# A change to a kernel

A Trainium2 kernel in raw Bass. Each change is traced through the code before it is run; then its result is given, and at the end why.

## The inputs

The reference program's inputs, by name, type and shape:

~~~text
x: float32 [16, 128, 256]
ctx_1024: float32 [16, 128, 256]
g_xattn: float32 [1]
g_ffn: float32 [1]
L0_xattn_ln_g: float32 [256]
L0_xattn_ln_b: float32 [256]
L0_xattn_cln_g: float32 [256]
L0_xattn_cln_b: float32 [256]
L0_xattn_Wq: float32 [256, 1024]
L0_xattn_Wkv: float32 [256, 128]
L0_xattn_Wo: float32 [1024, 256]
L0_xattn_Wff1: float32 [256, 2048]
L0_xattn_Wff2: float32 [1024, 256]
L0_ffn_gate_w: float32 [8, 256]
L0_ffn_up_w: float32 [8, 256, 256]
L0_ffn_up_b: float32 [8, 256]
L0_ffn_down_w: float32 [8, 256, 256]
L0_ffn_down_b: float32 [8, 256]
L0_ffn_sh_up_w: float32 [256, 256]
L0_ffn_sh_up_b: float32 [256]
L0_ffn_sh_down_w: float32 [256, 256]
L0_ffn_sh_down_b: float32 [256]
~~~

## The kernel

This version passes the check below. Parts that the changes do not touch are left out, as marked.

~~~python
from contextlib import ExitStack
import numpy as np
import concourse.bass as bass
from concourse import mybir
F32 = mybir.dt.float32
F32R = mybir.dt.float32r
I32 = mybir.dt.int32
ALU = mybir.AluOpType
ACT = mybir.ActivationFunctionType
AX = mybir.AxisListType
P = 128
NB, D = 16, 256
H, DH = 16, 64
FF = 1024
NE, HID = 8, 256
KT = D // P
NG = NB // 2
GT = 2 * P
NU = 8
# ... lines 20 to 31 left out
def mix_index(name, g, first, last):
    if g is None:
        return MIX_PRO.index(name)
    if first:
        return len(MIX_PRO) + MIX_FIRST.index(name)
    base = len(MIX_PRO) + len(MIX_FIRST) - len(MIX_MID)
    return g * len(MIX_MID) + (base + (MIX_LAST if last else MIX_MID).index(name))
# ... lines 39 to 44 left out
CHUNKS_A = ["wkv", "wq0", "wq1", "ff1_0", "ff2_0", "wo_0", "ff1_1", "ff1_2", "ff2_1", "wo_1", "ff1_3"]
# ... lines 46 to 49 left out
NCA = len(CHUNKS_A)
NPOS = NE + 1
# ... lines 52 to 54 left out
NTS = NB - 2
NCH = 2 * NTS
TILES = NCH + NE - 1
WINDOW = 4
NWIN = (TILES + 1) // WINDOW
# ... lines 60 to 68 left out
def program(nc, x, ctx_in, g_xattn, g_ffn, ln_g, ln_b, cln_g, cln_b, Wq, Wkv, Wo, Wff1, Wff2,
            gate_w, up_w, up_b, down_w, down_b, sh_up_w, sh_up_b, sh_down_w, sh_down_b, out):
    stack = ExitStack()
    with stack:
# ... lines 73 to 87 left out
        ident = sb("ident", [P, P])
# ... lines 89 to 137 left out
        shared_brow, brow = acts[:, 0:D], acts[:, D:D + 2 * NE * D]
        ones, before = vv[0][:, 0, :], vv[0][:, 1, :]
# ... lines 140 to 151 left out
        pack = spare[0:1, 940:940 + NWIN]
        rows_g = spare[:, 0:4 * D].rearrange("p (s n) -> p s n", s=4)
        xg = kz
# ... lines 155 to 160 left out
        norm_rows = nc.dram_tensor("norm_rows", (NTS * P, D), F32).ap()
        slot_rows = nc.dram_tensor("slot_rows", (TILES * P, D), F32).ap()
# ... lines 163 to 169 stand in the diff
        x_in = [sem(f"x_in{g}") for g in range(NG)]
        ctx_loaded = sem("ctx_loaded")
# ... lines 172 to 174 left out
        chunk_split_done = [sem(f"chunk_split_done{n}") for n in range(NCA)]
        ring_hi_done = sem("ring_hi_done")
        ring_ready = sem("ring_ready")
# ... lines 178 to 184 left out
        mix_filled = sem("mix_filled")
# ... lines 186 to 198 left out
        exp_done = sem("exp_done")
# ... lines 200 to 203 left out
        pT_ready = sem("pT_ready")
        pv_filled = sem("pv_filled")
        oh_done = sem("oh_done")
        o_ready = sem("o_ready")
        wo_done = sem("wo_done")
# ... lines 209 to 212 left out
        ff2_done = sem("ff2_done")
        x1_done = sem("x1_done")
# ... lines 215 to 222 left out
        shared_zeroed = sem("shared_zeroed")
        shared_brow_in = sem("shared_brow_in")
        brow_zeroed = sem("brow_zeroed")
# ... lines 226 to 234 left out
        gathered = [sem(f"gathered{i}") for i in range(4)]
        gT_filled = sem("gT_filled")
        xgh_done = sem("xgh_done")
        xg_ready = sem("xg_ready")
        tile_up_filled = sem("tile_up_filled")
# ... lines 240 to 256 left out
        def buffer(n):
            if n < NCA:
                i = n % NSTAGE
                return (stage[:, i, :] if i < 2 else spare[:, (i - 2) * 1024:(i - 1) * 1024]), i
            i = (n - NCA) % 4
# ... lines 262 to 268 stand in the diff
                    step(i * WINDOW + (2 + j), (2 + j) % 4, (i, j))
            for t in range(TILES - 1, TILES + 2):
                step(t, t % 4, None)
        def runs(t):
            return not isinstance(t, int) or 0 <= t < TILES
        def back(n):
            if n < 24:
                return xmT_t[:, n // 6, (n % 6) * D:(n % 6 + 1) * D].bitcast(F32)
            return rows_g[:, n - 24, :]
        def chunk_split(n):
            c, (src, _) = CHUNKS_A[n], buffer(n)
            i = int(c[-1])
            if c.startswith("wq"):
                return src, wq[0][:, i, :], wq[1][:, i, :]
            if c.startswith("ff1"):
                w = [t.rearrange("p k (h n) -> p (k h) n", h=2)[:, :, 256 * i:256 * i + 256] for t in wf1]
                return src.rearrange("p (k n) -> p k n", k=4), w[0], w[1]
            w = [t[:, 4 * i:4 * i + 4, :] for t in (wf2 if c.startswith("ff2") else wo)]
            return src.rearrange("p (k n) -> p k n", k=4), w[0], w[1]
        def expert_split(c):
            dst = shared if c == 0 else experts[:, (c - 1) * 2048:c * 2048].rearrange("p (m k n) -> p m k n", m=4, k=KT)
            return buffer(NCA + c)[0].rearrange("p (m k n) -> p m k n", m=2, k=KT), dst
        def chunk_loads(n):
# ... lines 292 to 303 left out
            if name.startswith("ff1"):
                src = Wff1.rearrange("(k p) (h n) -> p k h n", p=P, h=2)[:, :, :, 256 * i:256 * i + 256]
                dst = s.rearrange("p (k h n) -> p k h n", k=KT, h=2)
# ... lines 307 to 311 left out
        def landed(eng, n):
            eng.wait_ge(stage_full[buffer(n)[1]], stage_value(n))
        def split(eng, n):
            eng.wait_ge(chunk_split_done[n] if n < NCA else ring_ready, 1 if n < NCA else n - NCA + 1)
        def halves(bank_ap, two):
            return bank_ap[:, :].rearrange("p (a n) -> p a n", a=two)
        @block.sync
        def _(sp):
# ... lines 320 to 327 left out
            def load_chunk(n):
# ... lines 329 to 332 left out
                for dst, src in chunk_loads(n):
                    sp.dma_start(dst, src).then_inc(stage_full[buf], 16)
# ... lines 335 to 357 left out
            sp.wait_ge(shared_zeroed, 1)
# ... lines 359 to 361 left out
            sp.wait_ge(pT_filled, NG * NU)
# ... lines 363 to 366 left out
            sp.wait_ge(brow_zeroed, 1)
# ... lines 368 to 383 left out
        def _(pool):
            pool.memset(ident[:, :], 0.0).then_inc(ident_done, 1)
            pool.wait_ge(ident_done, 1)
            pool.affine_select(out=ident[:, :], in_=ident[:, :], compare_op=ALU.not_equal, fill=1.0, base=0,
                               pattern=[[-1, P]], channel_multiplier=1).then_inc(ident_done, 1)
            pool.dma_start(dbrow[0:1, :], sh_down_b.rearrange("(a n) -> a n", a=1)).then_inc(dbrow_in, 16)
            pool.dma_start(dbrow[1:NPOS, :], down_b).then_inc(dbrow_in, 16)
# ... lines 391 to 393 left out
            def split_lo(n):
                src, hi, lo = chunk_split(n)
                pool.wait_ge(chunk_hi_done, n)
                pool.tensor_tensor(lo, src, hi.bitcast(F32), ALU.subtract).then_inc(chunk_split_done[n], 1)
            def transposed_lo(dst, count, ready):
# ... lines 399 to 404 stand in the diff
                    pool.wait_ge(rden_done, u + 1)
                    pool.tensor_tensor(pr[:, s % 2], pr[:, s % 2],
                                       rden[:, s % 2, :].unsqueeze(2).broadcast_to((P, 4, P)),
                                       ALU.mult).then_inc(probs_ready, 1)
                    pool.wait_ge(uh_done, u + 1)
                    pool.tensor_tensor(uT[1][:, s % 2, :], uf[:, :], uT[0][:, s % 2, :].bitcast(F32),
# ... lines 411 to 416 stand in the diff
                if not last:
                    transposed_lo(xnT, g * 2 + 4, xnT_ready)
# ... lines 419 to 422 left out
            with pool.Fori(1, NG - 1) as g:
                iteration(g)
            iteration(NG - 1, last=True)
            pool.wait_ge(xnT_ready, NG)
            pool.iota(iota_lo, [[1, P]], base=0, channel_multiplier=0, allow_small_or_imprecise_dtypes=True)
# ... lines 428 to 459 stand in the diff
                if t >= 4:
                    pool.wait_ge(gT_filled, t - 3)
                pool.indirect_dma_start(rows_g[:, t % 4, :], None, norm_rows[:, :],
                                        bass.IndirectOffsetOnAxis(ap=slot_token[:, t:t + 1], axis=0)
                                        ).then_inc(gathered[t % 4], 16)
            pool.wait_ge(gT_filled, TILES)
            for i in range(4):
                pool.wait_ge(y_stored[i], 16 * len(range(i, TILES, 4)))
# ... lines 468 to 475 left out
        def _(act):
# ... lines 477 to 485 left out
            def transposed_hi(name, g, first, last, dst):
                act.wait_ge(mix_freed, mix_index(name, g, first, last) + 1)
                act.activation(dst[:, :, :], tf[:, :, :], ACT.Copy).then_inc(tfh_done, 1)
            def keys_values_hi(g, first, last):
                b = mix_ps[mix_bank("K", g, first, last)]
                act.wait_ge(mix_filled, mix_index("K", g, first, last) + 1)
# ... lines 492 to 497 left out
                act.wait_ge(mix_filled, mix_index("V", g, first, last) + 1)
                act.activation(vv[0][:, :, :], halves(b, 2)[:, :, 0:P], ACT.Copy).then_inc(vh_done, 1)
            def queries_hi(pair, g, first, last):
                b = mix_ps[mix_bank(f"QP{pair}", g, first, last)]
                act.wait_ge(mix_filled, mix_index(f"QP{pair}", g, first, last) + 1)
                act.activation(q[0][:, 2 * pair:2 * pair + 2, :], halves(b, 2), ACT.Copy).then_inc(qh_done, 1)
            def attended_hi(u, very_first):
                act.wait_ge(pv_filled, u + 1)
                if not very_first:
                    act.wait_ge(wo_done, u)
# ... lines 508 to 512 left out
            def probs_hi(u, very_first):
                act.wait_ge(pT_filled, u + 1)
                if not very_first:
                    act.wait_ge(pv_filled, u)
                act.activation(pT[0][:, :], t_ps[:, :], ACT.Copy).then_inc(pTh_done, 1)
            def iteration(g, first=False, last=False):
                for s in range(NU + 2):
# ... lines 520 to 522 left out
                    if 1 <= s <= NU:
                        act.wait_ge(mix_freed, mix_index(f"FF{s - 1}", g, first, last) + 1)
                        if not (first and s < 3):
                            act.wait_ge(ff2_done, u - 2)
                        act.activation(uT[0][:, (s - 1) % 2, :], uf[:, :], ACT.Copy).then_inc(uh_done, 1)
                    if s < NU:
# ... lines 529 to 534 left out
                        done.then_inc(exp_done, 1)
# ... lines 536 to 542 left out
                    if 1 <= s <= NU:
                        probs_hi(u - 1, first and s == 1)
                    if s < NU:
                        b = mix_ps[mix_bank(f"FF{s}", g, first, last)]
                        act.wait_ge(mix_filled, mix_index(f"FF{s}", g, first, last) + 1)
# ... lines 548 to 553 stand in the diff
                        transposed_hi("TXx", g, first, last, xnT[0])
                        keys_values_hi(g, first, last)
# ... lines 556 to 561 stand in the diff
                act.activation(hi, src, ACT.Copy).then_inc(chunk_hi_done, 1)
            split_hi(1)
            split_hi(2)
# ... lines 565 to 571 left out
            with act.Fori(1, NG - 1) as g:
                iteration(g)
            iteration(NG - 1, last=True)
            def up_bias(pos):
                act.activation(bias[:, :, :], cols[:, :, bass.ds(pos + 4, 1)], ACT.Copy).then_inc(bias_done, 1)
            def hidden_hi(step, parity, pos, n):
                act.wait_ge(bias_done, pos + 1)
                for m in range(KT):
                    act.wait_ge(up_filled, step * KT + (m + 1))
                    if not (isinstance(step, int) and step == 0):
                        act.wait_ge(h_ready, step * KT + (m - KT + 1))
                    act.activation(hf[:, m, 0:n], up_ps[2 * parity + m][:, 0:n], ACT.Silu,
                                   bias=bias[:, m, :]).then_inc(silu_done, 1)
                    act.wait_ge(silu_done, step * KT + (m + 1))
                    if m == 0:
                        if isinstance(step, int):
                            if step >= 2:
                                act.wait_ge(dn_filled, USE_DOWN[step - 2] + 2 if step < 6 else USE_DENSE + step - 5)
                        else:
                            act.wait_ge(dn_filled, step + (USE_DENSE - 5))
# ... lines 592 to 627 stand in the diff
                if runs(t - 1):
                    act.wait_ge(hT_filled, t)
                    if not (isinstance(t, int) and t < 3):
                        act.wait_ge(tile_down_filled, t - 2)
                    act.activation(hsT[0][(c + 1) % 2][:, :, :], halves(bank[4 + (c + 1) % 2], 4)[:, 0:2, :], ACT.Copy
# ... lines 633 to 639 left out
            with act.Fori(0, NE // 2 - 1) as i:
# ... lines 641 to 644 left out
        def _(dve):
# ... lines 646 to 694 left out
            def transposed(name, g, first, last, gn):
# ... lines 696 to 699 left out
                dve.wait_ge(mix_filled, n + 1)
# ... lines 701 to 721 left out
            def queries_lo(pair, g, first, last, gn):
                b = mix_ps[mix_bank(f"QP{pair}", g, first, last)]
                dve.wait_ge(qh_done, gn * 4 + (pair + 1))
                dve.tensor_tensor(q[1][:, 2 * pair:2 * pair + 2, :], halves(b, 2),
                                  q[0][:, 2 * pair:2 * pair + 2, :].bitcast(F32), ALU.subtract).then_inc(mix_freed, 1)
            def early_lo(n):
                src, hi, lo = chunk_split(n)
                dve.wait_ge(chunk_hi_done, n)
                dve.tensor_tensor(lo, src, hi.bitcast(F32), ALU.subtract).then_inc(chunk_split_done[n], 1)
# ... lines 731 to 775 left out
            def attended_lo(u):
# ... lines 777 to 781 left out
                done.then_inc(o_ready, 1)
            def x1_split(g, b):
                at = bass.ds(g * GT, GT)
                dve.tensor_scalar(xmT[0][:, :, at], halves(b, KT), 1.0, None, ALU.mult).then_inc(xmh_done, 1)
                dve.wait_ge(xmh_done, g + 1)
                return dve.tensor_tensor(xmT[1][:, :, at], halves(b, KT), xmT[0][:, :, at].bitcast(F32), ALU.subtract)
            def iteration(g, first=False, last=False):
# ... lines 789 to 797 left out
                for s in range(NU + 2):
                    u = g * NU + s
                    if s < NU:
                        dve.wait_ge(scores_filled, u + 1)
                        if not (first and s < 2):
                            dve.wait_ge(exp_done, u - 1)
# ... lines 804 to 809 left out
                    if s == 0 and not first:
                        dve.wait_ge(x1_done, g)
# ... lines 812 to 821 left out
                    if s == 5 and not first:
                        dve.wait_ge(mix_filled, mix_index("X1T", g, first, last) + 1)
# ... lines 824 to 826 left out
                    if s == 7 and not first:
                        b = mix_ps[mix_bank("GL", g, first, last)]
                        dve.wait_ge(mix_filled, mix_index("GL", g, first, last) + 1)
                        dve.tensor_copy(lgT[:, bass.ds(g * GT - GT, GT)], b[0:NE, 0:GT]).then_inc(mix_freed, 1)
                    if s < NU:
                        dve.wait_ge(exp_done, u + 1)
# ... lines 833 to 836 left out
                    if 1 <= s <= NU:
                        dve.wait_ge(pTh_done, u)
                        dve.tensor_tensor(pT[1][:, :], t_ps[:, :], pT[0][:, :].bitcast(F32), ALU.subtract
                                          ).then_inc(pT_ready, 1)
                    small_step()
                    if s < NU:
# ... lines 843 to 849 left out
                        dve.scalar_tensor_tensor(uf[:, :], b[:, 0:GT], 0.5, u1[:, :], ALU.mult, ALU.mult
# ... lines 851 to 860 left out
                    if s == NU and not last:
                        transposed("TXx", g, first, last, g + 1)
                        keys_values_lo(g, first, last, g + 1)
# ... lines 864 to 869 stand in the diff
                                         ).then_inc(x1_done, 1)
            dve.wait_ge(gates_done, 1)
            iteration(0, first=True)
            for g in range(2, NG):
                dve.wait_ge(x_in[g], 16)
            with dve.Fori(1, NG - 1) as g:
                iteration(g)
            iteration(NG - 1, last=True)
# ... lines 878 to 883 left out
            def hidden_lo(step, parity, n):
                for m in range(KT):
                    dve.wait_ge(hh_done, step * KT + (m + 1))
                    dve.tensor_tensor(hh[:, parity, 1, m, 0:n], hf[:, m, 0:n], hh[:, parity, 0, m, 0:n].bitcast(F32),
                                      ALU.subtract).then_inc(h_ready, 1)
# ... lines 889 to 898 left out
            def add_shared(j):
                for half in range(2):
                    add_tiles(USE_DOWN[j] + half, USE_DOWN[j] + half, TPS * j + 2 * half, 0)
            def add_dense(e, parity):
                add_tiles(e + USE_DENSE, USE_DENSE + parity, NTS, e + 1)
            def gate_logits(t0, t1, b, count, filled, copied):
# ... lines 905 to 909 left out
                dve.tensor_tensor(gb[:, T, :], lg[:, T, :], per_tile(g1, t0, t1), ALU.subtract).then_inc(shifted_done, 1)
# ... lines 911 to 924 left out
            def gate_second(t0, t1):
                T = slice(t0, t1)
                link(dve.scalar_tensor_tensor(lg[:, T, :], oh1[:, T, :], -2.0, ga[:, T, :], ALU.mult, ALU.add))
                link(dve.tensor_reduce(g2[:, T], lg[:, T, :], AX.X, ALU.max))
                link(dve.tensor_tensor(gb[:, T, :], lg[:, T, :], per_tile(g2, t0, t1), ALU.is_equal))
                link(dve.tensor_tensor(gb[:, T, :], gb[:, T, :], rio[:, T, :], ALU.mult))
                link(dve.tensor_reduce(g3[:, T], gb[:, T, :], AX.X, ALU.max))
                link(dve.tensor_tensor(lg[:, T, :], rio[:, T, :], per_tile(g3, t0, t1), ALU.is_equal))
            def gate_weights(t0, t1):
                T = slice(t0, t1)
                link(dve.scalar_tensor_tensor(g3[:, T], g1[:, T], 1e-20, g2[:, T], ALU.add, ALU.add))
                link(dve.reciprocal(g3[:, T], g3[:, T]))
                link(dve.tensor_scalar(g3[:, T], g3[:, T], gates[:, 1:2], None, ALU.mult))
                dve.tensor_tensor(g1[:, T], g1[:, T], g3[:, T], ALU.mult)
                link(dve.tensor_tensor(g2[:, T], g2[:, T], g3[:, T], ALU.mult))
# ... lines 940 to 945 stand in the diff
                              lg[:, 0:NTS, :], ALU.add).then_inc(chosen_done, 1)
# ... lines 947 to 957 stand in the diff
            a8, b8, c8 = small[:, 0:NE], small[:, NE:2 * NE], small[:, 2 * NE:3 * NE]
            link(dve.tensor_scalar(a8.bitcast(I32), pos[:, NTS, :], P - 1.0, None, ALU.add))
# ... lines 960 to 967 left out
            link(dve.tensor_tensor(other, ends, c8, ALU.subtract))
            dve.scalar_tensor_tensor(rank[:, :, :], other.unsqueeze(1).broadcast_to((P, NTS, NE)), float(P),
                                     pos[:, 0:NTS, :], ALU.mult, ALU.add).then_inc(dn_freed, 1)
            dve.wait_ge(dn_freed, USE_RANK + 1)
            dve.tensor_tensor(slots8[:, 0:NTS, :], rank[:, :, :], oh1[:, 0:NTS, :], ALU.mult)
            link(dve.tensor_tensor(slots8[:, NTS:NCH, :], rank[:, :, :], lg[:, 0:NTS, :], ALU.mult))
# ... lines 974 to 980 left out
            def hots(w):
# ... lines 982 to 984 left out
                dve.tensor_tensor(hi_hot[w], eq, token.unsqueeze(2).broadcast_to((P, WAVE, TCOLS)), ALU.mult)
                dve.tensor_tensor(lo_hot, flo[:, w * WAVE:(w + 1) * WAVE].unsqueeze(2).broadcast_to((P, WAVE, P)),
                                  iota_lo.unsqueeze(1).broadcast_to((P, WAVE, P)), ALU.is_equal).then_inc(hot_done, 1)
            hots(0)
            hidden_lo(2, 0, ST)
# ... lines 990 to 997 stand in the diff
            link(dve.tensor_scalar(tile_expert, tile_expert, NE - 1.0, None, ALU.min))
            by_window = tile_expert.rearrange("p (w k) -> p w k", k=WINDOW)
            link(dve.tensor_copy(pack, by_window[:, 0:NWIN, 0]))
            for k in range(1, WINDOW + 2):
# ... lines 1002 to 1009 stand in the diff
            dve.wait_ge(bias_stored, 16 * 6)
            x1_split(NG - 1, dn_ps[USE_X1T % 4]).then_inc(dn_freed, 1)
            def last_gate(t):
                if t == 1:
                    dve.wait_ge(last_logits_filled, 1)
                    dve.tensor_copy(last_lgT, bank[6][0:NE, D:2 * D]).then_inc(last_logits_copied, 1)
                if t == 2:
                    gate_logits(NTS, NB, bank[7][:, D:], 2, (last_logits_filled, 2), (last_logits_copied, 2))
# ... lines 1018 to 1021 left out
                if t == 5:
                    gate_weights(NTS, NB)
                    dve.tensor_tensor(oh1[:, NTS:NB, :], oh1[:, NTS:NB, :], per_tile(g1, NTS, NB), ALU.mult)
                    link(dve.tensor_tensor(lg[:, NTS:NB, :], lg[:, NTS:NB, :], per_tile(g2, NTS, NB), ALU.mult))
# ... lines 1026 to 1035 stand in the diff
                                      hsT[0][(c + 1) % 2][:, :, :].bitcast(F32), ALU.subtract).then_inc(hT_ready, 1)
                if runs(t - 2):
                    dve.wait_ge(tile_down_filled, t - 1)
                    b = (c + 2) % 4
                    if isinstance(t, int):
                        if t >= 6:
                            dve.wait_ge(y_stored[b], 16 * ((t - 2) // 4))
                    else:
                        i, j = loop
                        dve.wait_ge(y_stored[b], i * 16)
                    dve.tensor_copy(ys[:, b, :], bank[6 + c % 2][:, 0:D]).then_inc(y_copied, 1)
                if loop is None:
# ... lines 1048 to 1052 left out
            def add_back(t, i=None):
                n = 2 * t
                for c in range(2):
                    if i is None:
                        dve.wait_ge(back_in[t % 3], 32 * (t // 3 + 1))
                        at, src, w = xs[:, t, :], back(n + c), (g1, g2)[c][:, t:t + 1]
                        dve.wait_ge(back_added, n + c) if n + c else None
                    else:
                        dve.wait_ge(back_in[t], i * 32 + 32)
                        at = xs[:, bass.ds(i * 3 + t, 1), :].rearrange("p a n -> p (a n)")
                        src = xmT_t[:, bass.ds(i, 1), (n + c) * D:(n + c + 1) * D].rearrange("p a n -> p (a n)").bitcast(F32)
                        w = (g1, g2)[c][:, bass.ds(i * 3 + t, 1)]
                        if n + c:
                            dve.wait_ge(back_added, i * 6 + (n + c))
                    dve.scalar_tensor_tensor(at, src, w, at, ALU.mult, ALU.add).then_inc(back_added, 1)
            hidden_lo(STEPS + 1, 1, GT)
            add_dense(0, 0)
            with dve.Fori(0, NE // 2 - 1) as i:
# ... lines 1071 to 1078 stand in the diff
        @block.tensor
        def _(pe):
            def matmul3(ps, wts, mov, first, last):
# ... lines 1082 to 1084 left out
            def mix(name, g, first, last):
                n = mix_index(name, g, first, last)
                if not (isinstance(n, int) and n < 3):
                    pe.wait_ge(mix_freed, n - 2)
                return mix_ps[mix_bank(name, g, first, last)]
            def transposes(b, tiles):
                for i in range(2):
                    for k in range(KT):
                        done = pe.transpose(b[:, k * GT + i * P:k * GT + (i + 1) * P], tiles[:, i, k * P:(k + 1) * P],
                                            ident[:, :])
                return done
            def norm_T(name, g, first, last, gn):
# ... lines 1097 to 1099 left out
                transposes(b, xn[:, 0:2] if isx else xn[:, 2:4]).then_inc(mix_filled, 1)
            def keys(g, first, last, gn):
# ... lines 1102 to 1105 left out
                done.then_inc(mix_filled, 1)
            def values(g, first, last, gn):
                b = mix("V", g, first, last)
                for i in range(2):
                    for k in range(KT):
                        done = matmul3(b[:, i * GT:(i + 1) * GT], [t[:, k, i * P:(i + 1) * P] for t in cnT],
                                       [w[:, k, :].unsqueeze(1).broadcast_to((P, 2, P)) for w in wv],
                                       k == 0, k == KT - 1)
                done.then_inc(mix_filled, 1)
            def queries(pair, g, first, last, gn):
                b = mix(f"QP{pair}", g, first, last)
                pe.wait_ge(xnT_ready, gn + 1)
                for i in range(2):
                    m = 2 * pair + i
                    for k in range(KT):
                        done = matmul3(b[:, i * GT:(i + 1) * GT], [w[:, k, m * P:(m + 1) * P] for w in wq],
                                       [t[:, k, :] for t in xnT], k == 0, k == KT - 1)
                done.then_inc(mix_filled, 1)
# ... lines 1124 to 1128 left out
            def attend(u, s, very_first):
                pe.wait_ge(pT_ready, u + 1)
                if not very_first:
                    pe.wait_ge(o_ready, u)
                matmul3(pv_ps[:, :], [t[:, s % 2, :] for t in vv], [t[:, :] for t in pT], True, True
                        ).then_inc(pv_filled, 1)
            def project(u, s, last_of_group):
                pe.wait_ge(o_ready, u + 1)
                b = s % 2
                for m in range(2):
                    done = matmul3(out_ps[:, b * D:(b + 1) * D], [t[:, m, :] for t in oT],
                                   [w[:, 2 * (s // 2) + m, :] for w in wo], False, last_of_group)
                done.then_inc(wo_done, 1)
            def iteration(g, first=False, last=False):
# ... lines 1143 to 1145 left out
                for s in range(NU + 2):
                    u = g * NU + s
                    if s < NU:
                        if not (first and s < 2):
                            pe.wait_ge(exp_done, u - 1)
# ... lines 1151 to 1154 left out
                        if s in (4, 6):
                            pe.wait_ge(mix_freed, mix_index(f"QP{s // 2}", g, first, last) + 1)
# ... lines 1157 to 1168 left out
                    if s == 5 and not first:
                        b = mix("X1T", g, first, last)
                        pe.wait_ge(x1norm_done, g)
                        transposes(b, xn[:, 0:2]).then_inc(mix_filled, 1)
                    if s == 6 and not last:
                        norm_T("TXc", g, first, last, g + 1)
                    if s == 7 and not first:
                        b = mix("GL", g, first, last)
                        pe.wait_ge(gw_done, 2)
                        pe.wait_ge(mix_freed, mix_index("X1T", g, first, last) + 1)
                        logits(b, g - 1).then_inc(mix_filled, 1)
                    if s < NU:
# ... lines 1181 to 1187 left out
                        done.then_inc(mix_filled, 1)
                    if s == NU and not last:
                        norm_T("TXx", g, first, last, g + 1)
                    if 1 <= s <= NU:
                        pe.wait_ge(probs_ready, u)
                        if not (first and s == 1):
                            pe.wait_ge(pT_ready, u - 1)
                        for h in range(4):
                            done = pe.transpose(t_ps[:, h * P:(h + 1) * P], pr[:, (s - 1) % 2, h, :], ident[:, :])
                        done.then_inc(pT_filled, 1)
                    if 2 <= s <= NU:
                        chunk([5, 9][(s - 2) // 4])
                        project(u - 2, s - 2, False)
                    if 1 <= s <= NU:
                        pe.wait_ge(u_ready, u)
                        chunk([4, 8][(s - 1) // 4])
                        if s == 1 and not first:
                            pe.wait_ge(x1_done, g)
# ... lines 1206 to 1208 left out
                                           [w[:, s - 1, :] for w in wf2], s == 1 and b == 0, False)
                        done.then_inc(ff2_done, 1)
# ... lines 1211 to 1220 stand in the diff
            for k in range(KT):
                done = pe.transpose(bank[0][:, k * NROW:(k + 1) * NROW], rows[:, k * P:(k + 1) * P],
                                    ident[0:NROW, 0:NROW])
# ... lines 1224 to 1229 left out
            values(None, False, False, 0)
            split(pe, 1)
            split(pe, 2)
            queries(0, None, False, False, 0)
            queries(1, None, False, False, 0)
            iteration(0, first=True)
            with pe.Fori(1, NG - 1) as g:
# ... lines 1237 to 1266 left out
            def expert_w(e):
                def w(m, k, at, n):
                    first = e * 2048 + ((m * KT + k) * HID + at)
                    return experts[:, first:first + n] if isinstance(e, int) else experts[:, bass.ds(first, n)]
# ... lines 1271 to 1277 left out
            def dense_up(e, parity):
                up(e + STEPS, parity, expert_w(e), NTS * P, GT)
# ... lines 1280 to 1301 stand in the diff
            pe.matmul(b[:, 0:n], before, chosen, start=True, stop=False, skip_group_check=True)
            for d in range(1, NTS + 1):
# ... lines 1304 to 1314 left out
            ids = bank[3]
# ... lines 1316 to 1320 left out
            pe.wait_ge(x1norm_done, NG)
            transposes(b, ct[:, :, :]).then_inc(dn_filled, 1)
            for n in range(NE):
                split(pe, NCA + 1 + n)
            pe.wait_ge(brow_in, 32)
            pe.wait_ge(sorted_done, 1)
            pe.wait_ge(dn_freed, USE_X1T + 1)
            experts_of = None
# ... lines 1329 to 1344 stand in the diff
                if runs(t):
                    e = (experts_of >> (SHIFT * (k + 2))) & (NE - 1)
                    b = bank[2 + c % 2][:, 0:HID]
                    pe.wait_ge(xg_ready, t + 1)
                    add_bias(b, e * D)
                    for kt in range(KT):
# ... lines 1351 to 1356 stand in the diff
                    for kt in range(KT):
                        done = pe.transpose(b[:, kt * P:(kt + 1) * P], hs[:, (c + 1) % 2, kt * P:(kt + 1) * P], ident[:, :])
                    done.then_inc(hT_filled, 1)
                if loop is None and t == 0:
                    logits(bank[6][:, D:], NG - 1).then_inc(last_logits_filled, 1)
                if loop is None and t == 1:
                    pe.wait_ge(last_logits_copied, 1)
                    for i in range(2):
                        done = pe.transpose(bank[7][:, D + i * NE:D + (i + 1) * NE], last_lgT[:, i * P:(i + 1) * P],
                                            ident[0:NE, 0:NE])
                    done.then_inc(last_logits_filled, 1)
                if runs(t - 2):
                    e = (experts_of >> (SHIFT * k)) & (NE - 1)
                    b = bank[6 + c % 2][:, 0:D]
# ... lines 1371 to 1383 left out
            pe.wait_ge(y_copied, TILES)
# ... lines 1385 to 1408 left out
~~~

## The check

Each version is built for the chip and then run in the instruction-level simulator with its race detector on. The run must end, and the outputs must be finite and agree with the reference within bounds. A version can fail by a data race, a semaphore race, a deadlock, NaN or inf, wrong values, a read of memory that it has not written, or a refusal by the build. The simulator fills memory that was never written with NaN and refuses most reads of bytes that still belong to an earlier tile.

## Change 1, to the kernel above

~~~diff
--- before.py
+++ after.py
@@ -163,7 +163,7 @@
         bias_rows = nc.dram_tensor("bias_rows", (2, 2 * NE + 1, D), F32).ap()
         bank = [stack.enter_context(nc.psum_tensor(f"bank{i}", [P, 512], F32)) for i in range(8)]
         sc_ps, t_ps, pv_ps, out_ps, mix_ps = bank[0:2], bank[2], bank[3], bank[4], bank[5:8]
-        up_ps, dn_ps = bank[0:4], bank[4:8]
+        up_ps, dn_ps = bank[0:4], [*bank[5:8], bank[4]]
         rows_in = sem("rows_in")
         gates_loaded = sem("gates_loaded")
         dbrow_in = sem("dbrow_in")
@@ -262,7 +262,7 @@
             return (stage[:, i, :] if i < 2 else pr.rearrange("p s h n -> p (s h n)") if i == 2
                     else spare[:, 1024:2048]), i
         def tile_loop(eng, step):
-            for t in range(-1, WINDOW + 2):
+            for t in range(-2, WINDOW + 2):
                 step(t, t % 4, None)
             with eng.Fori(1, (TILES - 3) // WINDOW) as i:
                 for j in range(WINDOW):
@@ -399,6 +399,12 @@
                 pool.wait_ge(tfh_done, count)
                 pool.tensor_tensor(dst[1][:, :, :], tf[:, :, :], dst[0][:, :, :].bitcast(F32), ALU.subtract
                                    ).then_inc(ready, 1)
+            def expert_lo(c):
+                src, dst = expert_split(c)
+                pool.wait_ge(ring_hi_done, c + 1)
+                for m in range(2):
+                    done = pool.tensor_tensor(dst[:, 2 * m + 1], src[:, m], dst[:, 2 * m].bitcast(F32), ALU.subtract)
+                done.then_inc(ring_ready, 1)
             def iteration(g, first=False, last=False):
                 for s in range(NU):
                     u = g * NU + s
@@ -411,6 +417,10 @@
                                        ALU.subtract).then_inc(u_ready, 1)
                     if s == 6 and not last:
                         transposed_lo(cnT, g * 2 + 3, cnT_ready)
+                    if s == 4 and last:
+                        pool.memset(shared_brow.bitcast(F32), 0.0).then_inc(shared_zeroed, 1)
+                    if s == 6 and last:
+                        expert_lo(0)
                     if first:
                         for n in CHUNK_SLOT.get(s, []):
                             split_lo(n)
@@ -428,32 +438,19 @@
             pool.iota(iota_tile, [[1, 40]], base=0, channel_multiplier=0, allow_small_or_imprecise_dtypes=True)
             pool.iota(token, [[P, NTS]], base=0, channel_multiplier=1, allow_small_or_imprecise_dtypes=True
                       ).then_inc(sort_consts, 1)
-            def split_expert(c):
-                src, dst = expert_split(c)
-                landed(pool, NCA + c)
-                if c < 2:
-                    for m in range(2):
-                        done = pool.tensor_scalar(dst[:, 2 * m], src[:, m], 1.0, None, ALU.mult)
-                    done.then_inc(ring_hi_done, 1)
-                pool.wait_ge(ring_hi_done, c + 1)
-                for m in range(2):
-                    done = pool.tensor_tensor(dst[:, 2 * m + 1], src[:, m], dst[:, 2 * m].bitcast(F32), ALU.subtract)
-                done.then_inc(ring_ready, 1)
-            pool.wait_ge(mix_filled, mix_index("QP3", NG - 1, False, True) + 1)
-            pool.memset(shared_brow.bitcast(F32), 0.0).then_inc(shared_zeroed, 1)
-            split_expert(0)
-            pool.wait_ge(mix_filled, mix_index("FF7", NG - 1, False, True) + 1)
-            split_expert(1)
-            pool.wait_ge(ff2_done, NG * NU)
-            pool.wait_ge(wo_done, NG * NU)
+            pool.wait_ge(pv_filled, NG * NU)
             pool.memset(ones.bitcast(F32), 1.0)
-            pool.memset(brow.bitcast(F32), 0.0).then_inc(brow_zeroed, 1)
             pool.memset(before.bitcast(F32), 1.0).then_inc(sort_consts, 1)
             pool.wait_ge(sort_consts, 2)
             pool.affine_select(out=before, in_=before.bitcast(F32), compare_op=ALU.is_gt, fill=0.0,
                                base=0, pattern=[[1, P]], channel_multiplier=-1).then_inc(sort_consts, 1)
-            for c in range(2, NPOS):
-                split_expert(c)
+            for c in range(1, 5):
+                expert_lo(c)
+            pool.wait_ge(ff2_done, NG * NU)
+            pool.wait_ge(wo_done, NG * NU)
+            pool.memset(brow.bitcast(F32), 0.0).then_inc(brow_zeroed, 1)
+            for c in range(5, NPOS):
+                expert_lo(c)
             pool.wait_ge(rows_stored, 16 * (NG - 1))
             pool.wait_ge(sorted_done, 1)
             for t in range(TILES):
@@ -548,6 +545,8 @@
                         if not (first and s == 0):
                             act.wait_ge(u1_done, u)
                         act.activation(th[:, :], b[:, GT:2 * GT], ACT.Tanh, scale=0.5).then_inc(tanh_done, 1)
+                    if s == 5 and last:
+                        expert_hi(0)
                     if s == 6 and not last:
                         transposed_hi("TXc", g, first, last, cnT[0])
                     if s == NU and not last:
@@ -556,6 +555,10 @@
                 if not last:
                     queries_hi(0, g, first, last)
                     queries_hi(1, g, first, last)
+            def expert_hi(c):
+                src, dst = expert_split(c)
+                landed(act, NCA + c)
+                act.activation(dst[:, 0::2], src, ACT.Copy).then_inc(ring_hi_done, 1)
             def split_hi(n):
                 src, hi, _ = chunk_split(n)
                 landed(act, n)
@@ -592,36 +595,30 @@
                     act.activation(hh[:, parity, 0, m, 0:n], hf[:, m, 0:n], ACT.Copy).then_inc(hh_done, 1)
             act.wait_ge(cols_done, 1)
             up_bias(0)
+            expert_hi(1)
+            expert_hi(2)
             act.wait_ge(shifted_done, 1)
             act.activation(ga[:, 0:NTS, :], gb[:, 0:NTS, :], ACT.Exp).then_inc(gexp_done, 1)
+            expert_hi(3)
             act.wait_ge(rows_stored, 16 * (NG - 1))
-            def expert_hi(c):
-                src, dst = expert_split(c)
-                landed(act, NCA + c)
-                act.activation(dst[:, 0::2], src, ACT.Copy).then_inc(ring_hi_done, 1)
             hidden_hi(0, 0, 0, ST)
             act.wait_ge(wo_done, NG * NU)
-            act.wait_ge(ring_hi_done, 2)
-            expert_hi(2)
-            expert_hi(3)
+            for c in (4, 5):
+                expert_hi(c)
             hidden_hi(1, 1, 0, ST)
-            for c in (4, 5, 6):
+            for c in (6, 7):
                 expert_hi(c)
             hidden_hi(2, 0, 0, ST)
-            for c in (7, 8):
-                expert_hi(c)
+            expert_hi(8)
             def tile_step(t, c, loop):
-                if runs(t + 1):
-                    act.wait_ge(gT_filled, t + 2)
-                    if not (isinstance(t, int) and t < 1):
-                        act.wait_ge(tile_up_filled, t)
-                    act.activation(xg[0][:, (c + 1) % 2], halves(bank[(c + 1) % 2], 4)[:, 0:2, :], ACT.Copy
-                                   ).then_inc(xgh_done, 1)
                 if runs(t):
                     act.wait_ge(tile_up_filled, t + 1)
                     if not (isinstance(t, int) and t < 2):
                         act.wait_ge(hT_filled, t - 1)
                     act.activation(hs[:, c % 2, :], bank[2 + c % 2][:, 0:HID], ACT.Silu).then_inc(tile_silu_done, 1)
+                if runs(t + 2):
+                    act.wait_ge(gT_filled, t + 3)
+                    act.activation(xg[0][:, c % 2], halves(bank[c % 2], 4)[:, 0:2, :], ACT.Copy).then_inc(xgh_done, 1)
                 if loop is None and t == 3:
                     act.wait_ge(shifted_done, 2)
                     act.activation(ga[:, NTS:NB, :], gb[:, NTS:NB, :], ACT.Exp).then_inc(gexp_done, 1)
@@ -864,6 +861,9 @@
                 if not last:
                     queries_lo(0, g, first, last, g + 1)
                     queries_lo(1, g, first, last, g + 1)
+                if not last:
+                    residual(g)
+            def residual(g):
                 dve.wait_ge(wo_done, g * NU + NU)
                 at = xs[:, bass.ds(g * 2, 2), :]
                 dve.scalar_tensor_tensor(at, halves(out_ps, 2), gates[:, 0:1], at, ALU.mult, ALU.add
@@ -940,6 +940,7 @@
             gate_logits(0, NTS, dn_ps[USE_LT], 1, (dn_filled, USE_LT + 1), (dn_freed, USE_LT + 1))
             gate_first(0, NTS, 1)
             hidden_lo(0, 0, ST)
+            residual(NG - 1)
             gate_second(0, NTS)
             dve.memset(chosen[:, NTS * NE:].bitcast(F32), 0.0)
             dve.tensor_tensor(chosen[:, 0:NTS * NE].rearrange("p (t e) -> p t e", e=NE), oh1[:, 0:NTS, :],
@@ -947,11 +948,11 @@
             hidden_lo(1, 1, ST)
             link(dve.memset(comb[:, 0, :], 1.0))
             link(dve.tensor_scalar(comb[:, 0, :], comb[:, 0, :], gates[:, 1:2], None, ALU.mult))
-            add_shared(0)
             def last_norm(steps):
                 for k in steps:
                     norm_step(NG + 1, k, 4, 6, None, None, NG - 1, (x1norm_done, NG - 1))
             last_norm(range(0, 6))
+            add_shared(0)
             dve.wait_ge(dn_filled, USE_RANK + 1)
             dve.wait_ge(sort_consts, 3)
             pos = dn_ps[USE_RANK % 4][:, 0:(NTS + 1) * NE].rearrange("p (t e) -> p t e", e=NE)
@@ -990,8 +991,6 @@
             add_shared(1)
             dve.wait_ge(wave_used, 1)
             hots(1)
-            add_shared(2)
-            gate_weights(0, NTS)
             link(dve.tensor_tensor(tile_cmp, iota_tile[0:1, :].unsqueeze(2).broadcast_to((1, 40, NE)),
                                    ends[0:1, :].unsqueeze(1).broadcast_to((1, 40, NE)), ALU.is_ge))
             link(dve.tensor_reduce(tile_expert, tile_cmp, AX.X, ALU.add))
@@ -1002,8 +1001,10 @@
                 link(dve.scalar_tensor_tensor(pack, by_window[:, k // WINDOW:k // WINDOW + NWIN, k % WINDOW],
                                               float(1 << (SHIFT * k)), pack, ALU.mult, ALU.add))
             link(dve.tensor_copy(window, pack))
+            add_shared(2)
             dve.wait_ge(wave_used, 2)
             dve.tensor_copy(slot_token, bank[3][:, 0:TILES]).then_inc(sorted_done, 1)
+            gate_weights(0, NTS)
             last_norm(range(6, LN_STEPS))
             norm_apply(NG + 1, x_tiles(NG - 1), ct[:, :, :], 4, x1norm_done)
             dve.wait_ge(dn_filled, USE_X1T + 1)
@@ -1026,10 +1027,10 @@
                     link(dve.tensor_tensor(comb[:, 1:NPOS, NTS:NB].rearrange("p e t -> p t e"), oh1[:, NTS:NB, :],
                                            lg[:, NTS:NB, :], ALU.add))
             def tile_step(t, c, loop):
-                if runs(t + 1):
-                    dve.wait_ge(xgh_done, t + 2)
-                    dve.tensor_tensor(xg[1][:, (c + 1) % 2], halves(bank[(c + 1) % 2], 4)[:, 0:2, :],
-                                      xg[0][:, (c + 1) % 2].bitcast(F32), ALU.subtract).then_inc(xg_ready, 1)
+                if runs(t + 2):
+                    dve.wait_ge(xgh_done, t + 3)
+                    dve.tensor_tensor(xg[1][:, c % 2], halves(bank[c % 2], 4)[:, 0:2, :], xg[0][:, c % 2].bitcast(F32),
+                                      ALU.subtract).then_inc(xg_ready, 1)
                 if runs(t - 1):
                     dve.wait_ge(hTh_done, t)
                     dve.tensor_tensor(hsT[1][(c + 1) % 2][:, :, :], halves(bank[4 + (c + 1) % 2], 4)[:, 0:2, :],
@@ -1071,8 +1072,8 @@
                 for j in range(2):
                     hidden_lo(i * 2 + (STEPS + 2 + j), j, GT)
                     add_dense(i * 2 + (1 + j), (1 + j) % 2)
-                for t in range(3):
-                    add_back(t, i)
+                    for t in ((0,), (1, 2))[j]:
+                        add_back(t, i)
             add_dense(NE - 1, 1)
             for t in range(9, NTS):
                 add_back(t)
@@ -1211,10 +1212,11 @@
                 if not last:
                     keys(g, first, last, g + 1)
                 attend(g * NU + (NU - 1), NU - 1, False)
-                if not last:
-                    values(g, first, last, g + 1)
-                    queries(0, g, first, last, g + 1)
-                    queries(1, g, first, last, g + 1)
+                if last:
+                    return
+                values(g, first, last, g + 1)
+                queries(0, g, first, last, g + 1)
+                queries(1, g, first, last, g + 1)
                 project(g * NU + (NU - 1), NU - 1, True)
             pe.wait_ge(ident_done, 2)
             pe.wait_ge(rows_in, 16 * 7)
@@ -1280,22 +1282,22 @@
             def dense_down(e, parity):
                 pe.wait_ge(h_ready, e * KT + (STEPS * KT + KT))
                 down(e + STEPS, parity, expert_w(e), e * D + NE * D, down_bank(e + USE_DENSE, parity), 0)
-            pe.wait_ge(exp_done, NG * NU)
-            pe.wait_ge(pT_ready, NG * NU)
-            pe.wait_ge(o_ready, NG * NU)
             pe.wait_ge(mix_freed, len(MIX_PRO) + len(MIX_FIRST) + (NG - 2) * len(MIX_MID) + len(MIX_LAST))
-            pe.wait_ge(x1_done, NG)
             b = down_bank(USE_LT)
             for t in range(NTS):
                 done = pe.transpose(b[:, t * NE:(t + 1) * NE], lgT[:, t * P:(t + 1) * P], ident[0:NE, 0:NE])
             done.then_inc(dn_filled, 1)
             split(pe, NCA)
+            pe.wait_ge(exp_done, NG * NU)
             shared_up(0)
+            project(NG * NU - 1, NU - 1, True)
+            pe.wait_ge(pT_ready, NG * NU)
             shared_up(1)
             pe.wait_ge(shared_brow_in, 32)
             pe.wait_ge(sort_consts, 3)
             shared_down(0)
             b = down_bank(USE_RANK)
+            pe.wait_ge(x1_done, NG)
             n = (NTS + 1) * NE
             pe.wait_ge(sort_consts, 3)
             pe.wait_ge(chosen_done, 1)
@@ -1329,16 +1331,6 @@
             def tile_step(t, c, loop):
                 nonlocal experts_of
                 k = loop[1] if loop else t - 2 if t < WINDOW + 2 else t - 2 - (NWIN - 1) * WINDOW
-                if runs(t + 1):
-                    g = (c + 1) % 4
-                    if loop:
-                        pe.wait_ge(gathered[g], loop[0] * 16 + 16 * ((3 + loop[1]) // 4 + 1))
-                    else:
-                        pe.wait_ge(gathered[g], 16 * ((t + 1) // 4 + 1))
-                    b = bank[(c + 1) % 2]
-                    for kt in range(KT):
-                        done = pe.transpose(b[:, kt * P:(kt + 1) * P], rows_g[:, g, kt * P:(kt + 1) * P], ident[:, :])
-                    done.then_inc(gT_filled, 1)
                 if (isinstance(t, int) and t in (-1, TILES - 1)) or (loop and loop[1] == 0):
                     w = loop[0] if loop else 0 if t < 0 else NWIN - 1
                     experts_of = pe.value_load(window[0:1, bass.ds(w, 1)], min_val=0, max_val=(1 << (6 * SHIFT)) - 1)
@@ -1351,6 +1343,13 @@
                         done = matmul3(b, [x[:, c % 2, kt, :] for x in xg], [expert_w(e)(a, kt, 0, HID) for a in range(2)],
                                        False, kt == KT - 1)
                     done.then_inc(tile_up_filled, 1)
+                if runs(t + 2):
+                    g = (c + 2) % 4
+                    pe.wait_ge(gathered[g], loop[0] * 16 + 32 if loop else 16 * ((t + 2) // 4 + 1))
+                    b = bank[c % 2]
+                    for kt in range(KT):
+                        done = pe.transpose(b[:, kt * P:(kt + 1) * P], rows_g[:, g, kt * P:(kt + 1) * P], ident[:, :])
+                    done.then_inc(gT_filled, 1)
                 if runs(t - 1):
                     pe.wait_ge(tile_silu_done, t)
                     b = bank[4 + (c + 1) % 2]
~~~

### Trace

1. Diff, hunk by hunk.
- `dn_ps` becomes banks 5, 6, 7, 4.
- `tile_loop` starts at -2; its `Fori` and its tail are untouched.
- Pool: `expert_lo`; in the last group, the `shared_brow` memset at s == 4 and `expert_lo(0)` at s == 6.
- Pool tail: `split_expert` goes, with the waits on QP3, FF7 and the landed chunks. `pv_filled` guards `ones`/`before`, and the `brow` memset moves after `expert_lo(1..4)`.
- ACT: `expert_hi(0)` at s == 5 of the last group, `expert_hi(1..8)` spread out. The `xg[0]` copy is now for tile t + 2, slot `c % 2`.
- DVE: `residual` is split out, with the last call after `hidden_lo(0)`; `add_shared` and `gate_weights` move; the `xg[1]` half is for t + 2; `add_back` is interleaved.
- PE: the last `project` comes after `shared_up(0)`; the waits on `exp_done`, `pT_ready`, `o_ready`, `x1_done` move; row transposes are for t + 2, after the up matmuls.

2. Banks. Does the new order of `dn_ps` collide with the delayed `project` in `out_ps = bank[4]`? `USE_LT` is read as `dn_ps[USE_LT]`; if it is 0, it is now bank 5, one of the mix banks, covered by the wait on all `mix_freed`. `shared_down(0)` takes two uses, and rank then takes the fourth, bank 4. The new `pe.wait_ge(x1_done, NG)` stands before the rank matmuls, and `x1_done` comes from `residual`, which reads `out_ps`. The numeric `USE_` values are left out, but the printed call order gives this sequence. No collision appears.

3. Up banks. `shared_up(0)` writes banks 0 and 1, formerly scores. `exp_done >= NG * NU` precedes it, and the exponentials are the last use of the scores. `shared_up(1)` writes banks 2 and 3: `pT_ready` covers `t_ps`, and `project`'s `pe.wait_ge(o_ready, u + 1)` covers `pv_ps`. Closed.

4. Does the last residual wait in a circle? DVE runs `hidden_lo(0)`, then waits `wo_done = NG * NU`. PE issues `shared_up(0)`, then `project`, whose `o_ready` was posted inside DVE's iteration. `shared_up(0)` needs `ring_ready` 1 from Pool's s == 6, which needs ACT's `expert_hi(0)` at s == 5. PE waits for `x1_done` only after `shared_down(0)`. There is no circle among these lines.

5. Expert splits. `ring_hi_done` now has ACT as its only source, c + 1 after expert c, and Pool waits for exactly that. ACT reaches `expert_hi(1)` after waiting for the tanh input of FF7, so the old FF7 condition still holds through `ring_hi_done`. Where `experts` lies, and where the sync queue loads chunks 2 to 8 relative to `sp.wait_ge(brow_zeroed, 1)`, is left out. If chunk 4 were loaded after that wait, `expert_lo(4)` would block `brow_zeroed`. This stays open and is not relied on.

6. DVE moves. `pack` lies at `spare[0:1, 940:...]` inside `rows_g`. It is copied into `window` before `sorted_done`, and the gathers wait for `sorted_done`, so no gather overwrites it early. `gate_weights` changes `g1` and `g2`, and the printed later users are the last gate and `add_back`. No fault is visible there.

7. Tile loop numbers. `NTS = 16 - 2 = 14`, `NCH = 28`, `TILES = 28 + 8 - 1 = 35`, so real tiles are 0 to 34. `Fori(1, (35 - 3) // 4)` is `Fori(1, 8)`. Elsewhere `Fori(1, NG - 1)` is followed by `iteration(NG - 1)`, so the end is exclusive and i runs 1 to 7. The looped t is `4i + 2 + j`: 6 to 9 at i = 1, 30 to 33 at i = 7. The prologue is t = -2 to 5 and the tail is 34, 35, 36, so every step appears once.

8. First trips of the new prefetch. At t = -2, `c = 2`, `g = (c + 2) % 4 = 0`, and the wait is `16 * (0 // 4 + 1) = 16`, tile 0. At t = -1, g is 1, tile 1. At t = 0, PE does the up matmuls after `xg_ready >= 1`, then tile 2 into bank 0. DVE has finished reading tile 0 from that bank, since it posted `xg_ready` 1. ACT rewrites `xg[0][:, 0]` at t = 0 only after `tile_up_filled` 1. The slot reuse is ordered.

9. Middle trip, i = 1. For j = 0, t = 6 and tile 8 is in g = 0; the wait is `loop[0] * 16 + 32 = 48`, three gathers (tiles 0, 4, 8). For j = 3, t = 9 and tile 11 is in g = 3; 48 is again three gathers (3, 7, 11). The folded formula is right for these.

10. Last trip: does `runs(t + 2)` stop at the end? `runs` is `not isinstance(t, int) or 0 <= t < TILES`, so for the loop's register value it is always true. At i = 7, j = 3, t is 33 and t + 2 is 35, one past the last tile 34. The old lookahead of one gave 34, which is valid, so the unchanged loop bound fitted it.

11. What happens for tile 35? Here `c = (2 + 3) % 4 = 1` and `g = 3`. PE executes `pe.wait_ge(gathered[3], 7 * 16 + 32)`, that is 144. Pool's `for t in range(TILES):` posts `gathered[t % 4]`, 16 each. For slot 3 the tiles are 3, 7, 11, 15, 19, 23, 27, 31: eight gathers, a maximum of 128. A ninth would be tile 35, which Pool never issues. The wait for 144 cannot be met.

12. Could another increment fill it? `gathered[i]` appears only on this gather among the printed lines, and the other queues have no reason to post it. The neighbours follow: at t = 33 ACT waits `gT_filled >= 36` and DVE waits `xgh_done >= 36`, and PE would have to pass the 144 wait to supply the 36th. PE never reaches tile 33's down step or tile 34. Pool's final waits on `y_stored` then stall too.

13. Weighing. The stall in steps 10 to 12 comes from constants and loops all printed, and holds on every schedule. The open question of step 5 would also be a stall, an earlier one. Before i = 7, the traced accesses to banks and `xg` slots are ordered, so no printed line gives an earlier fault of another kind. The forecast is a hang with PE stuck on `gathered[3]`.

Verdict before the run: it deadlocks (chance of passing: 3 in 100).

### Result

The version deadlocked.

~~~text
DeadlockException: Deadlock detected!
simulate(): machine quiescent with 16 timeline(s) still parked — deadlock:
  The program has branches, so an instruction said to be still to come may never run.
  Core 0: PE is stuck at I-5611 (Matmult, kernel.py:1351): gathered3 (Sem191) is 128 and must be >= 144. Everything found on this core that adds to it has run; PL I-571 (DMACopy, kernel.py:459) is the last in program order.
  Core 0: PL is stuck at I-587 (EventSemaphore, just before kernel.py:469): y_stored0 (Sem202) is 128 and must be >= 144. SP I-219 (DMACopy, kernel.py:375) would add 16, but comes 1 instruction after I-217, where SP is stuck.
  Core 0: SP is stuck at I-217 (DMACopy, ke
~~~

## Trying a fix

Steps 10 and 11 found it: at i = 7, j = 3 the looped `runs(t + 2)` admits tile 35, so PE waits for 144 on `gathered3`, whose eight gathers give 128. PL's `y_stored0` 128 against 144 is the stall that step 12 expected.

~~~diff
--- before.py
+++ after.py
@@ -265,8 +265,8 @@
             for t in range(-2, WINDOW + 2):
                 step(t, t % 4, None)
-            with eng.Fori(1, (TILES - 3) // WINDOW) as i:
+            with eng.Fori(1, (TILES - 3) // WINDOW - 1) as i:
                 for j in range(WINDOW):
                     step(i * WINDOW + (2 + j), (2 + j) % 4, (i, j))
-            for t in range(TILES - 1, TILES + 2):
+            for t in range(TILES - 1 - WINDOW, TILES + 2):
                 step(t, t % 4, None)
         def runs(t):
@@ -1331,7 +1331,7 @@
             def tile_step(t, c, loop):
                 nonlocal experts_of
-                k = loop[1] if loop else t - 2 if t < WINDOW + 2 else t - 2 - (NWIN - 1) * WINDOW
-                if (isinstance(t, int) and t in (-1, TILES - 1)) or (loop and loop[1] == 0):
-                    w = loop[0] if loop else 0 if t < 0 else NWIN - 1
+                k = loop[1] if loop else t - 2 if t < WINDOW + 2 else (t - 2) % WINDOW
+                if (isinstance(t, int) and t in (-1, TILES - 1 - WINDOW, TILES - 1)) or (loop and loop[1] == 0):
+                    w = loop[0] if loop else 0 if t < 0 else (t - 2) // WINDOW
                     experts_of = pe.value_load(window[0:1, bass.ds(w, 1)], min_val=0, max_val=(1 << (6 * SHIFT)) - 1)
                 if runs(t):
~~~

The loop now ends at t = 29, and steps 30 to 36 are unrolled, so `runs(35)` is false on PE, ACT and DVE. PE loads window 7 at t = 30 and window 8 at t = 34, and `k` keeps its former values. Slots 0 to 2 reach 144 through their ninth gather. The risks are left-out lines that treat unrolled steps specially, registers for the extra load, and a later fault in the interleaved `add_back` calls. Chance of passing: 84 in 100.

The patched version passed the check.

The pass confirms that the build accepts the extra unrolled steps and that no later fault shows; the patched version was not run on a chip. The patch cures the fault: the prefetch of t + 2 stays, and the request for tile 35 is gone. It gives up four looped steps, t = 30 to 33, as a hardware-loop trip. The loop hunks and the window hunks were not tested apart. PE, ACT and DVE share the mended `tile_loop`.

## Why change 1 failed

The deciding rule comes from the code and the message: a wait above the sum of its increments never ends. Before the change, a lookahead of one kept the last looped step inside the tiles, so the guard that admits every loop register did no harm. The Trainium skill's page "Debugging Trainium Hangs" lists unsatisfiable semaphore waits as a cause of hangs, so a chip would likely hang too (not run).

The trace in hindsight. The forecast of the trace was right, and steps 10 and 11 decided it. Step 7's exclusive loop end was inferred; the wait for 144 agrees with i = 7. The question in step 12, whether another increment could fill `gathered[3]`, is settled by "Everything found on this core that adds to it has run". The doubt left in step 5 is settled as well: PE comes to the tile loop after its `split` waits and reached the last trip, so the expert loads did not block, and the patched version ran to its end. Steps 2 and 5 rested on left-out lines, the `USE_` values and the sync queue's order; the pass shows no fault there.

To carry over. When a prefetch distance grows inside a hardware loop whose bounds check is skipped for register indices, recompute the last trip's lookahead against the tile count and compare its wait with the total the producer can post.
